# A change to a kernel

A Trainium2 kernel in Tile. Each change is traced through the code before it is run; then its result is given, and at the end why.

## The inputs

The reference program's inputs, by name, type and shape:

~~~text
x: float32 [16, 112, 256]
ctx_1024: float32 [16, 375, 256]
mask_BxS2_bf1: bool [16, 375]
mask_1x1xSxS2_ik1: int32 [1, 1, 112, 375]
g_xattn: float32 [4]
g_ffn: float32 [4]
L0_xattn_wq: float32 [256, 256]
L0_xattn_bq: float32 [256]
L0_xattn_wk: float32 [256, 256]
L0_xattn_bk: float32 [256]
L0_xattn_wv: float32 [256, 256]
L0_xattn_bv: float32 [256]
L0_xattn_ln_g: float32 [256]
L0_xattn_ln_b: float32 [256]
L0_xattn_kan_base_w: float32 [256, 256]
L0_xattn_kan_spline_w: float32 [256, 256, 8]
L0_xattn_kan_spline_scaler: float32 [256, 256]
L0_ffn_Wq: float32 [256, 256]
L0_ffn_routers: float32 [255, 256]
L0_ffn_leaf_keys: float32 [256, 256]
L0_ffn_leaf_values: float32 [256, 256]
L0_ffn_Wout_w: float32 [256, 256]
L0_ffn_Wout_b: float32 [256]
L1_xattn_Wq: float32 [1024, 256]
L1_xattn_Wkv: float32 [2048, 256]
L1_xattn_Wout: float32 [256, 1024]
L1_xattn_b_out: float32 [256]
L1_ffn_w1: float32 [8, 256, 128]
L1_ffn_b1: float32 [8, 128]
L1_ffn_w2: float32 [8, 128, 256]
L1_ffn_b2: float32 [8, 256]
L1_ffn_centroids: float32 [8, 256]
L1_ffn_w_route: float32 [8, 256]
L2_xattn_Wq: float32 [256, 256]
L2_xattn_bq: float32 [256]
L2_xattn_Wk: float32 [256, 256]
L2_xattn_bk: float32 [256]
L2_xattn_Wv: float32 [256, 256]
L2_xattn_bv: float32 [256]
L2_xattn_Wo: float32 [256, 256]
L2_xattn_bo: float32 [256]
L2_ffn_ln_w: float32 [256]
L2_ffn_Wg: float32 [256, 8]
L2_ffn_bg: float32 [8]
L2_ffn_W1a: float32 [8, 256, 1024]
L2_ffn_b1a: float32 [8, 1024]
L2_ffn_W1b: float32 [8, 256, 1024]
L2_ffn_b1b: float32 [8, 1024]
L2_ffn_W2: float32 [8, 1024, 256]
L2_ffn_b2: float32 [8, 256]
L3_xattn_Wq: float32 [256, 256]
L3_xattn_bq: float32 [256]
L3_xattn_Wk: float32 [256, 256]
L3_xattn_bk: float32 [256]
L3_xattn_Wv: float32 [256, 256]
L3_xattn_bv: float32 [256]
L3_xattn_Wo: float32 [256, 256]
L3_xattn_bo: float32 [256]
L3_ffn_w1: float32 [8, 704, 256]
L3_ffn_w2: float32 [8, 256, 704]
L3_ffn_w3: float32 [8, 704, 256]
L3_ffn_new_w1: float32 [1, 704, 256]
L3_ffn_new_w2: float32 [1, 256, 704]
L3_ffn_new_w3: float32 [1, 704, 256]
L3_ffn_gate_weight: float32 [8, 256]
L3_ffn_new_gate_weight: float32 [1, 256]
L3_ffn_gate_bias: float32 [1]
~~~

## The kernel

This version passes the check below. Parts that the changes do not touch are left out, as marked.

~~~python
from contextlib import ExitStack
import numpy as np
import concourse.bacc as bacc
import concourse.bass as bass
import concourse.tile as tile
from concourse import mybir
from concourse._compat import with_exitstack
from concourse.bass_utils import run_bass_kernel_spmd
from concourse.masks import make_identity, make_upper_triangular
F32 = mybir.dt.float32
U8 = mybir.dt.uint8
BF16 = mybir.dt.bfloat16
# ... lines 13 to 15 left out
AX = mybir.AxisListType
PSUM = bass.MemoryType.PSUM
P = 128
NB, S, KV, D = 16, 112, 375, 256
KC = 125
T = NB * S
NT = T // P
HT = NT // 2
GT = 4 * S
LN_EPS = 1e-5
MASKED = 2.0 ** 50
FMAX = 3.4028234663852886e38
# ... lines 28 to 31 left out
BK = 256
# ... lines 33 to 35 left out
_COLS = {}
def _col_layout():
    at = 0
# ... lines 39 to 43 left out
        _COLS[name] = (at, n)
        at += n
    return at
NCOL = _col_layout()
_ROWS = {}
def _row_layout():
    at = 0
# ... lines 51 to 54 left out
        _ROWS[name] = (at, n)
# ... lines 56 to 58 left out
C_M8, C_M9, C_KT, C_COS, C_SIN = 0, 64, 145, 520, 632
C_CEN = 744
NCON = 752
@with_exitstack
def flamingo_kernel(ctx, tc, a, out):
# ... lines 64 to 70 stand in the diff
    def wslot(name):
        return wpool.tile([P, 2048], F32, tag="w", name=name)
    def load_w(name, src=None):
        t = wslot(name)
        src = a[name] if src is None else src
        n = src.shape[1]
        nc.sync.dma_start(t[:, :n], src)
        return t
    def ps_pair(name):
        return psum.tile([P, 2, 512], F32, tag="s", name=name)
    def ps_pt(name):
        return psum.tile([P, 512], F32, tag="pt", name=name)
    def ps_o(name):
        return psum.tile([P, 512], F32, tag="o", name=name, bufs=1)
    def ps_mm(name):
        return psum.tile([P, 512], F32, tag="mm", name=name, bufs=1)
# ... lines 87 to 92 left out
    cols = const.tile([P, NCOL], F32, name="cols")
# ... lines 94 to 96 left out
    con = const.tile([P, NCON], F32, name="con")
# ... lines 98 to 100 left out
    hT = const.tile([P, 2, T], F32, name="hT")
    ident = const.tile([P, P], F32, name="ident")
    make_identity(nc, ident)
    ident_b = const.tile([P, P], BF16, name="ident_b")
    nc.vector.tensor_copy(ident_b, ident)
    def col(name, i=0):
        at, n = _COLS[name]
        return cols[:, at + i:at + i + 1]
    def cmat(name, k, n):
        at, _ = _COLS[name]
        return cols[:, at + k * n:at + (k + 1) * n]
# ... lines 112 to 117 stand in the diff
    nc.scalar.activation(gt, rows[:, g_at:g_at + 8], AF.Tanh)
    def g_x(i):
        return gt[:, i:i + 1]
    def g_f(i):
        return gt[:, 4 + i:5 + i]
    def inv_sqrt(pool, dst, src, eps, scale=1.0):
# ... lines 124 to 126 left out
    def to_hT(h, n0, n, scale_by=None):
# ... lines 128 to 138 left out
    def layernorm(pool, after=None, scale_by=None, keep=None):
        for half in range(2):
            n0 = half * HT
            st = pool.tile([P, HT, 6], F32, tag="st", name=f"st{half}", bufs=2)
# ... lines 143 to 162 left out
    def mm2(dst, lhs, rhs):
        for k in range(2):
            nc.tensor.matmul(dst, lhs(k), rhs(k), start=(k == 0), stop=(k == 1))
    def gated_add(pool, n, ps, g, bias):
        src = ps
        if bias is not None:
            t = pool.tile([P, D], F32, tag="oadd", name=f"oadd{n}", bufs=2)
            nc.vector.tensor_tensor(t, ps, bias, ALU.add)
            src = t
        nc.vector.scalar_tensor_tensor(x[:, n, :], src, g, x[:, n, :], ALU.mult, ALU.add)
    def context(pool, tag, b):
        cb = pool.tile([P, 2, KV], F32, tag="cb", name=f"{tag}cb{b}", bufs=2)
        nc.sync.dma_start(cb, cv[:, :, b * KV:(b + 1) * KV])
        return cb
# ... lines 177 to 193 left out
        mx = pool.tile([P, NT], F32, tag="gmx", name="gmx", bufs=1)
# ... lines 195 to 211 left out
        ps = ps_o(name)
# ... lines 213 to 215 left out
    def add_gated_biases(pool, gates, which):
        gT = pool.tile([8, T], F32, tag="gT", name="gT", bufs=1)
        for n0 in range(0, NT, 4):
            m = min(4, NT - n0)
            tp = ps_mm(f"gtp{n0}")
            for i in range(m):
                nc.tensor.transpose(tp[:8, i * P:(i + 1) * P], gates[:, n0 + i, :], ident)
            nc.scalar.copy(gT[:, n0 * P:(n0 + m) * P], tp[:8, :m * P])
        for n in range(NT):
            ps = ps_pt(f"gb{n}")
            nc.tensor.matmul(
                ps[:, :D], gT[:, n * P:(n + 1) * P], e_rows[:, which, :], start=True, stop=True
# ... lines 228 to 234 stand in the diff
        units = NB * nu
        def bank(t, name, n=1, bufs=1):
            shape = [P, 512] if n == 1 else [P, n, 512]
            return pp.tile(shape, F32, tag=t, name=f"{tag}{name}", bufs=bufs)
        made = {}
        def kv_tasks(w):
            b, un = divmod(w, nu)
            def k_part(c):
                if c == 0:
                    if un == 0:
                        made["cb", b] = context(pool, tag, b)
                    made["kT", w] = pool.tile(
                        [P, nc_, KV], F32, tag="kT", name=f"{tag}kT{w}", bufs=3
                    )
                ps = bank("mm", f"kps{w}_{c}", bufs=n_mm)
                mm2(ps[:, :KV], lambda k: wk(k, un * nc_ + c), lambda k: made["cb", b][:, k, :])
                k_out(made["kT", w][:, c, :], ps[:, :KV], c)
            def v_part(i):
                if i == 0:
                    made["v", w] = pool.tile([KC, 3, W], F32, tag="v", name=f"{tag}v{w}", bufs=3)
                ps = bank("mm", f"vps{w}_{i}", bufs=n_mm)
                mm2(ps[:KC, :W], lambda k: made["cb", b][:, k, i * KC:(i + 1) * KC],
                    lambda k: wv(k, un))
                if i == 1:
                    nc.scalar.copy(made["v", w][:, i, :], ps[:KC, :W])
                else:
                    nc.vector.tensor_copy(made["v", w][:, i, :], ps[:KC, :W])
            return [lambda c=c: k_part(c) for c in range(nc_)] + [
                lambda i=i: v_part(i) for i in range(3)]
        def q_tasks(G):
            n = qb * S
            def q_part(c):
                if c == 0:
                    made["qT", G] = pool.tile(
                        [P, nu * nc_, n], F32, tag="qT", name=f"{tag}qT{G}", bufs=2
                    )
                ps = bank("mm", f"qps{G}_{c}", bufs=n_mm)
                mm2(ps[:, :n], lambda k: wq(k, c), lambda k: hT[:, k, G * n:(G + 1) * n])
                q_out(made["qT", G][:, c, :], ps[:, :n], c, G)
            return [lambda c=c: q_part(c) for c in range(nu * nc_)]
# ... lines 275 to 291 left out
            mx = pool.tile([S, 2], F32, tag="mx", name=f"{tag}mx{w}_{p}", bufs=3)
            sums = pool.tile([S, 2], F32, tag="sums", name=f"{tag}sums{w}_{p}", bufs=3)
# ... lines 294 to 315 left out
        def by_keys(w, p):
            pe = made["pe", w, p]
            tp = bank("tp", f"tp{w}_{p}", 2)
            for j in range(2):
                for i in range(3):
                    nc.tensor.transpose(
                        tp[:KC, j, i * S:(i + 1) * S], pe[:, j, i * KC:(i + 1) * KC],
                        ident[:S, :S],
                    )
            pT = pool.tile([KC, 2, 3 * S], F32, tag="pT", name=f"{tag}pT{w}_{p}", bufs=3)
            made["pT", w, p] = pT
            if p % 2 == 0:
                nc.vector.tensor_copy(pT, tp[:KC, :, :3 * S])
            else:
                nc.scalar.copy(pT, tp[:KC, :, :3 * S])
        def values(w, p):
            if p == 0:
                made["po", w] = bank("po", f"po{w}")
            po, pT, v = made["po", w], made["pT", w, p], made["v", w]
            for i in range(3):
                for j in range(2):
                    c, p0 = where(p, j)
                    h = 2 * p + j
                    nc.tensor.matmul(
                        po[p0:p0 + hd, c * S:(c + 1) * S], v[:, i, h * hd:(h + 1) * hd],
                        pT[:, j, i * S:(i + 1) * S], start=i == 0, stop=i == 2,
                    )
            if p == 3:
                b, un = divmod(w, nu)
                late[:0] = unit_done(b, un, po, bank)
        late = []
# ... lines 347 to 349 left out
        for s in range(len(steps) + 3):
            if s < len(steps):
                w, p = steps[s]
                if p == 0:
                    if w % (nu * qb) == 0 and w + nu * qb < units:
                        late += q_tasks(w // (nu * qb) + 1)
                    if w + 1 < units:
                        late[:0] = kv_tasks(w + 1)
                scores(w, p)
            if late:
                late.pop(0)()
            if 2 <= s < len(steps) + 2:
# ... lines 362 to 570 stand in the diff
    make_upper_triangular(nc, tri_b, 1.0, diag=False)
    token_no = const.tile([P, NT], F32, name="token_no")
# ... lines 573 to 575 left out
    count = const.tile([P, P], F32, name="count")
# ... lines 577 to 584 left out
    dram = ctx.enter_context(tc.tile_pool(name="dram", bufs=1, space=bass.MemoryType.DRAM))
# ... lines 586 to 596 left out
        def small(shape, name, dt=F32, pool=pool):
# ... lines 598 to 647 left out
        one = small([P, NT, n_e], "one")
# ... lines 649 to 684 left out
        ps = ps_mm(f"{tag}slot")
# ... lines 686 to 697 left out
    def expert_blocks(pool, tag, n_e, weights, chunks, biased, ei, tok, gs, dst, scale_by=None):
# ... lines 699 to 766 left out
    def w3(t, at, n):
        return t[:, at:at + 2 * n].rearrange("p (k n) -> p k n", k=2)
    with tc.tile_pool(name="yT", bufs=1) as yTp:
        yT = yTp.tile([P, 2, T], F32, name="yT")
        wq, wk, wv, wbase = (w3(w_l0, i * 512, D) for i in range(4))
# ... lines 772 to 777 left out
        with tc.tile_pool(name="l0n", bufs=2) as pool:
            layernorm(pool)
        stage.close()
        with tc.tile_pool(name="l0x", bufs=2) as pool:
# ... lines 782 to 826 left out
            for b0 in range(0, NB, 4):
                for c in range(2):
                    tp = ps_pt(f"ytp{b0}_{c}")
                    for i in range(4):
                        nc.tensor.transpose(
                            tp[:, i * S:(i + 1) * S], y[:, b0 + i, c * P:(c + 1) * P], ident[:S, :S]
                        )
                    nc.vector.tensor_scalar(
                        yT[:, c, b0 * S:(b0 + 4) * S], tp[:, :GT], col("lng", c), col("lnb", c),
# ... lines 836 to 841 stand in the diff
                yb = yT[:, :, t0:t0 + 256]
                def add_terms(src, w, first, last):
                    for i in range(2):
                        for c in range(2):
                            nc.tensor.matmul(
                                acc[:, i, :D], src[:, c, i * P:(i + 1) * P], w(c),
# ... lines 848 to 852 left out
                for j in range(8):
# ... lines 854 to 866 left out
                    sp = pool.tile([P, 2, 256], F32, tag="sp", name=f"sp{t0}_{j}", bufs=3)
                    nc.vector.tensor_tensor(sp, s2, s1, ALU.subtract)
# ... lines 869 to 874 stand in the diff
        all3[n] = dram.tile([E3, *one], F32, name=f"all_{n}")
        for e in range(E3):
            tc.keep_in_program_order(
                nc.gpsimd.dma_start(all3[n][e], a[n][e] if e < 8 else a["new_" + n])
            )
    wq, wr, wl, wo = (w3(w_l0f, i * 512, D) for i in range(4))
    w_l1x = [load_w(n) for n in ("w_l1q", "w_l1k", "w_l1v", "w_l1o")]
    with tc.tile_pool(name="l0f", bufs=1) as pool:
        layernorm(pool)
        for half in range(2):
            qT = pool.tile([P, 2, HT * P], F32, tag="qT", name=f"fq{half}")
            gl = pool.tile([P, HT, 2 * P], F32, tag="gl", name=f"gl{half}")
            gr = pool.tile([P, HT, 2 * P], F32, tag="gr", name=f"gr{half}")
# ... lines 888 to 926 left out
            for s0 in range(0, HT * P, GT):
                for c in range(2):
                    ps = ps_mm(f"frp{half}_{s0}_{c}")
                    mm2(ps[:, :GT], lambda k: wl[:, k, c * P:(c + 1) * P],
                        lambda k: lT[:, k, s0:s0 + GT])
                    nc.vector.tensor_copy(rT[:, c, s0:s0 + GT], ps[:, :GT])
            for n in range(HT):
# ... lines 934 to 939 stand in the diff
    with tc.tile_pool(name="l1x", bufs=2) as pool, tc.tile_pool(
        name="a1ps", bufs=1, space=PSUM
    ) as pp:
        wq, wk, wv = (w.rearrange("p (k n) -> p k n", k=2) for w in w_l1x[:3])
        wo = w_l1x[3].rearrange("p (k n) -> p k n", k=8)
        def mask1(b):
            mu = pool.tile([S, KV], U8, tag="mu", name=f"mu{b}", bufs=2)
            nc.sync.dma_start(mu, a["mask1"][b].partition_broadcast(S))
            nm = pool.tile([S, KV], F32, tag="nm", name=f"nm{b}", bufs=2)
            nc.vector.tensor_scalar(nm, mu, -FMAX, FMAX, ALU.mult, ALU.add)
            return nm
        def q_out1(dst, ps, c, G):
            if c % 2:
                nc.scalar.activation(dst, ps, AF.Copy, scale=-0.125)
            else:
                nc.vector.tensor_scalar(dst, ps, -0.125, None, ALU.mult)
        def k_out1(dst, ps, c):
            if c % 2:
# ... lines 958 to 963 stand in the diff
            if b % 4 == 0 and un == 0:
                oT1[G] = pool.tile([P, 8, GT], F32, tag="oT", name=f"a1oT{G}", bufs=2)
            nc.scalar.copy(
                oT1[G][:, 4 * un:4 * un + 4, (b % 4) * S:(b % 4 + 1) * S],
                po[:, :4 * S].rearrange("p (c t) -> p c t", c=4),
            )
            def tile_of(n):
                ps = bank("mm", f"ops{n}", bufs=3)
                at = 0
                while at < P:
                    G_, c0 = divmod(n * P + at, GT)
                    m = min(P - at, GT - c0)
                    for k in range(8):
                        nc.tensor.matmul(
                            ps[at:at + m, :D], oT1[G_][:, k, c0:c0 + m], wo[:, k, :],
                            start=k == 0, stop=k == 7,
                        )
                    at += m
                gated_add(pool, n, ps[:, :D], g_x(1), row("bo1"))
            return [lambda n=n: tile_of(n) for n in range(NT)
                    if un == 1 and b * S < (n + 1) * P <= (b + 1) * S]
        attention8(
# ... lines 986 to 997 stand in the diff
            for n in range(HT):
                j_ = pool.tile([P, D], F32, tag="junk", name=f"junk{half}_{n}")
                at = half * HT + n
# ... lines 1001 to 1019 left out
        both = pool.tile([P, NT, 16], F32, name="both", bufs=1)
# ... lines 1021 to 1030 left out
        for e in range(E1):
            for t0, tn in BLOCKS:
# ... lines 1033 to 1035 left out
                nc.scalar.activation(hid[:, :tn], ps[:, :tn], AF.Gelu, bias=col("b1", e))
                for i in range(tn // P):
                    n = t0 // P + i
                    po = ps_pt(f"e1o{e}_{n}")
                    nc.tensor.matmul(
# ... lines 1041 to 1101 stand in the diff
                ss = pool.tile([P, HT], F32, tag="ss", name=f"ss{half}")
                for n in range(HT):
                    j_ = pool.tile([P, D], F32, tag="junk", name=f"junk2{half}_{n}")
# ... lines 1105 to 1119 left out
            two = pool.tile([P, NT, E2], F32, name="two", bufs=1)
            nc.vector.tensor_scalar(two, rk, 1.5, None, ALU.is_lt)
            gates = softmax_of(pool, lg, two, E2, g_f(2))
            ei, tok, gs = dispatch(pool, keep, "d2", rk, gates, E2)
# ... lines 1124 to 1129 stand in the diff
            ts = []
# ... lines 1131 to 1134 left out
            bias = biases.tile([P, 2, 1, 8], F32, tag="bias", name=f"bias2_{b}")
# ... lines 1136 to 1139 left out
        with tc.tile_pool(name="l2f", bufs=2) as pool:
# ... lines 1141 to 1143 left out
                store2, "lnw",
# ... lines 1145 to 1160 stand in the diff
        at = _COLS["bqP"][0]
        nc.vector.tensor_tensor(bqs, cols[:, at:at + 2], cols[:, at + 2:at + 4], ALU.add)
        m3i = pool.tile([S, KV], I32, name="m3i", bufs=1)
        nc.gpsimd.dma_start(m3i, a["mask3"])
        off = pool.tile([S, KV], F32, name="off", bufs=1)
        nc.vector.tensor_copy(off, m3i)
        least = pool.tile([S, 1], F32, name="least", bufs=1)
# ... lines 1168 to 1174 stand in the diff
            )
# ... lines 1176 to 1201 stand in the diff
            layernorm(pool, keep=hx)
# ... lines 1203 to 1216 left out
            two = pool.tile([P, NT, E3], F32, name="two", bufs=1)
# ... lines 1218 to 1233 left out
        with tc.tile_pool(name="l3f", bufs=2) as pool:
# ... lines 1235 to 1262 left out
    con = np.zeros((P, NCON), np.float32)
    for at, n in ((C_M8, 8), (C_M9, 9)):
# ... lines 1265 to 1269 left out
    cos, sin = np.cos(ang).astype(np.float32), np.sin(ang).astype(np.float32)
# ... lines 1271 to 1301 left out
    rot = _rotated()
    wq, wk = g["L2_xattn_Wq"].T, g["L2_xattn_Wk"].T
    bq, bk = g["L2_xattn_bq"], g["L2_xattn_bk"]
# ... lines 1305 to 1323 left out
    cols = {
        "bq0": _columns(g["L0_xattn_bq"]), "bk0": _columns(g["L0_xattn_bk"]),
        "lng": _columns(g["L0_xattn_ln_g"]), "lnb": _columns(g["L0_xattn_ln_b"]),
        "b1": _columns(g["L1_ffn_b1"]),
        "bqA": _columns(_in_slots(bq, bq)), "bqB": _columns(_in_slots(bq[rot], bq[rot])),
        "bkC": _columns(_in_slots(bk, bk[rot])),
# ... lines 1330 to 1349 left out
    arrays, args = {}, {}
    for name, v in _lay_out(inputs).items():
        arrays[f"in_{name}"] = v
        args[name] = nc.dram_tensor(
            f"in_{name}", v.shape, mybir.dt.from_np(v.dtype), kind="ExternalInput"
        ).ap()
# ... lines 1356 to 1360 left out
~~~

## The check

Each version is built for the chip and then run in the instruction-level simulator with its race detector on. The run must end, and the outputs must be finite and agree with the reference within bounds. A version can fail by a data race, a semaphore race, a deadlock, NaN or inf, wrong values, a read of memory that it has not written, or a refusal by the build. The simulator fills memory that was never written with NaN and refuses most reads of bytes that still belong to an earlier tile. Tile gives a tile its slot at its first write; tiles of one tag take their slots in the order in which the code first writes them, while other ready work may be reordered; a deadlock over slots is found when the kernel is built.

## Change 1, to the kernel above

~~~diff
--- before.py
+++ after.py
@@ -64,7 +64,7 @@
     nc = tc.nc
     const = ctx.enter_context(tc.tile_pool(name="const", bufs=1))
     wpool = ctx.enter_context(tc.tile_pool(name="wpool", bufs=6))
-    stage = ExitStack()
+    stage, kv_stage = ExitStack(), ExitStack()
     psum = None
     def banks(tag):
         return tc.tile_pool(name=f"{tag}ps", bufs=2, space=PSUM)
@@ -112,6 +112,15 @@
     def row(name, parts=P):
         at, n = _ROWS[name]
         return rows[:parts, at:at + n]
+    b2x = const.tile([P, 2, 2], F32, name="b2x")
+    qk_at = [_COLS[n][0] for n in ("bqA", "bkC")]
+    for h in range(8):
+        for i in range(2):
+            p0 = 32 * (h % 4)
+            nc.scalar.dma_start(
+                b2x[16 * h:16 * h + 16, i, :],
+                a["cols"][p0:p0 + 16, qk_at[i] + h // 4:qk_at[i] + 4:2],
+            )
     psum = stage.enter_context(banks("l0"))
     gt = const.tile([P, 8], F32, name="gt")
     g_at = _ROWS["gx"][0]
@@ -228,7 +237,7 @@
             )
             nc.vector.tensor_tensor(x[:, n, :], ps[:, :D], x[:, n, :], ALU.add)
     def attention8(pool, pp, tag, hd, nu, qb, wq, wk, wv, q_out, k_out, unit_done, n_sc, n_mm,
-                   mask_of=None):
+                   mask_of=None, beside=()):
         hc = P // hd
         nc_ = 8 // hc
         W = 8 * hd
@@ -362,209 +371,209 @@
                 by_keys(*steps[s - 2])
             if late:
                 late.pop(0)()
+            if s < len(beside):
+                beside[s]()
             if s >= 3:
                 values(*steps[s - 3])
             if late and (len(late) > 6 or s >= len(steps)):
                 late.pop(0)()
         for t in late:
             t()
-    ROUNDS = [(0, 3), (3, 6), (6, 8)]
-    def attention16(pool, pp, tag, q_out, k_done, wq, wk, wv, wo, bk, bv_at, bias, g,
-                    nm=None, maskT=None):
-        H = 8
-        units = 2 * NB
-        def bank(t, name, n=1):
-            shape = [P, 512] if n == 1 else [P, n, 512]
-            return pp.tile(shape, F32, tag=t, name=f"{tag}{name}")
+    def to_slots(dst, src):
+        for h in range(8):
+            p0 = 32 * (h % 4)
+            nc.sync.dma_start(dst[p0:p0 + 16, h // 4::2, :], src[16 * h:16 * h + 16, :, :])
+    half_on = [(r // 16) * 16 + (r + 8) % 16 for r in range(32)]
+    def rotary(pool, tag, dst, src, cos, sin, sign):
+        rot = pool.tile(list(src.shape), F32, tag="rot", name=f"rot{tag}", bufs=1)
+        nc.vector.stream_shuffle(rot, src, half_on)
+        nc.vector.scalar_tensor_tensor(rot, rot, sign, sin, ALU.mult, ALU.mult)
+        nc.vector.scalar_tensor_tensor(dst, src, sign, cos, ALU.mult, ALU.mult)
+        nc.vector.tensor_tensor(dst, dst, rot, ALU.add)
+    def kv_store(tag):
+        k = dram.tile([NB, P, 2, KV], F32, name=f"{tag}ks")
+        v = dram.tile([NB, KC, 3, 512], F32, name=f"{tag}vs")
+        return k, v
+    def keys_and_values(pool, tag, wk, wv, bk, store):
+        ks, vs = store
+        vts = [pool.tile([KC, 3, 16, 32], F32, name=f"{tag}v{i}", bufs=1) for i in range(2)]
+        for t in vts:
+            nc.gpsimd.memset(t, 1.0)
+        for b in range(NB):
+            cb = context(pool, tag, b)
+            kc = pool.tile([P, 2, KV], F32, tag="kc", name=f"{tag}kc{b}", bufs=2)
+            for c in range(2):
+                ps = ps_pt(f"{tag}kps{b}_{c}")
+                mm2(ps[:, :KV], lambda k: wk(k, c), lambda k: cb[:, k, :])
+                nc.scalar.activation(kc[:, c, :], ps[:, :KV], AF.Identity, bias=bk[:, c:c + 1])
+            nc.sync.dma_start(ks[b], kc)
+            vt = vts[b % 2]
+            for i0, n in ((0, 2), (2, 1)):
+                ps = ps_o(f"{tag}vps{b}_{i0}") if n == 2 else ps_mm(f"{tag}vps{b}_{i0}")
+                for i in range(n):
+                    mm2(ps[:KC, i * D:(i + 1) * D],
+                        lambda k: cb[:, k, (i0 + i) * KC:(i0 + i + 1) * KC], wv)
+                nc.scalar.copy(
+                    vt[:, i0:i0 + n, :, :16],
+                    ps[:KC, :n * D].rearrange("p (i h e) -> p i h e", i=n, h=16),
+                )
+            nc.sync.dma_start(vs[b], vt.rearrange("p i h e -> p i (h e)"))
+    def queries(pool, tag, wq, q_out, bufs):
+        qT = pool.tile([P, 4, T], F32, name=f"{tag}qT", bufs=1)
+        nc.gpsimd.memset(qT, 0.0)
+        def group(G):
+            qc = pool.tile([P, 2, GT], F32, tag="qc", name=f"{tag}qc{G}", bufs=bufs)
+            ps = ps_pair(f"{tag}qps{G}")
+            for c in range(2):
+                mm2(ps[:, c, :GT], lambda k: wq(k, c), lambda k: hT[:, k, G * GT:(G + 1) * GT])
+            rest = q_out(qc, ps, G)
+            def finish():
+                if rest is not None:
+                    rest()
+                to_slots(qT[:, :, G * GT:(G + 1) * GT], qc)
+            if bufs == 4:
+                return finish
+            finish()
+            return lambda: None
+        return qT, [group(G) for G in range(4)]
+    def attention16(pool, pp, tag, qT, finish_q, store, nm=None, maskT=None):
+        ks, vs = store
+        units = 4 * NB
+        oT = hT
         def fixed(shape, name, n, fill):
             ts = [pool.tile(shape, F32, name=f"{tag}{name}{i}", bufs=1) for i in range(n)]
             for t in ts:
                 nc.vector.memset(t, fill)
             return ts
         kTs = fixed([P, 4, KV], "kT", 3, 1.0)
-        qTs = fixed([P, 4, GT], "qT", 2, 0.0)
-        vs = fixed([KC, 3, 16, 32], "v", 3, 1.0)
-        mxs = fixed([S, H, 32], "mx", 2, 0.0)
+        mxs = fixed([S, 4, 32], "mx", 3, 0.0)
+        mi = pp.tile([P, 512], F32, name=f"{tag}mi", bufs=1)
+        M_MX, M_PO, M_OD, M_OT = 0, S, 2 * S, 2 * S + P
+        tiles = {}
+        def mm(*args, **kw):
+            tc.keep_in_program_order(nc.tensor.matmul(*args, **kw))
+        def tr(*args):
+            tc.keep_in_program_order(nc.tensor.transpose(*args))
+        def load(b):
+            to_slots(kTs[b % 3], ks[b])
+            tiles["v", b] = pool.tile([KC, 3, 512], F32, tag="v", name=f"{tag}v{b}", bufs=3)
+            nc.sync.dma_start(tiles["v", b], vs[b])
+        def cols_of(b):
+            return slice(b * S, (b + 1) * S)
+        def scores(u):
+            b, gr = divmod(u, 4)
+            kT, mx = kTs[b % 3], mxs[u % 3]
+            sc = pp.tile([P, 4, 512], F32, tag="sS", name=f"{tag}sc{u}", bufs=1)
+            for j in range(4):
+                p0 = 32 * j
+                mm(sc[:S, j, :KV], qT[p0:p0 + 32, gr, cols_of(b)], kT[p0:p0 + 32, gr, :],
+                   start=True, stop=True)
+            if nm is None:
+                nc.vector.tensor_reduce(mx[:, :, 16], sc[:S, :, :KV], AX.X, ALU.min)
+            else:
+                for j in range(4):
+                    ms = pool.tile([S, KV], F32, tag="ms", name=f"{tag}ms{u}_{j}", bufs=2)
+                    nc.vector.tensor_tensor_reduce(
+                        ms, sc[:S, j, :KV], nm, 1.0, FMAX, ALU.add, ALU.min, mx[:, j, 16:17]
+                    )
+        def maxima(u):
+            b, gr = divmod(u, 4)
+            tr(mi[:, M_MX:M_MX + S], mxs[u % 3].rearrange("p h r -> p (h r)"), ident[:S, :S])
+            qa = pool.tile([P, S], F32, tag="qa", name=f"{tag}qa{u}", bufs=3)
+            nc.vector.tensor_tensor(
+                qa, mi[:, M_MX:M_MX + S], qT[:, gr, cols_of(b)], ALU.subtract
+            )
+            tiles["qa", u] = qa
+        def by_keys(r):
+            heads = range(3 * r, min(3 * r + 3, 4 * units))
+            n = len(heads)
+            st = pp.tile([P, 3, 512], F32, tag="sT", name=f"{tag}st{r}", bufs=1)
+            if maskT is not None:
+                for i in range(n):
+                    mm(st[:KC, i, :3 * S], ident_b[:KC, :KC], maskT, start=True, stop=False)
+            for c in range(3):
+                for i, h in enumerate(heads):
+                    kT, qa, p0 = kTs[h // 16 % 3], tiles["qa", h // 4], 32 * (h % 4)
+                    mm(st[:KC, i, c * S:(c + 1) * S],
+                       kT[p0:p0 + 32, h // 4 % 4, c * KC:(c + 1) * KC], qa[p0:p0 + 32, :],
+                       start=maskT is None, stop=maskT is None or c == 2)
+            pT = pool.tile([KC, 3, 3 * S], F32, tag="pT", name=f"{tag}pT{r}", bufs=4)
+            nc.scalar.activation(pT[:, :n, :], st[:KC, :n, :3 * S], AF.Exp)
+            tiles["pT", r] = pT
+        def values(u):
+            v = tiles["v", u // 4]
+            for c in range(3):
+                for h in range(4 * u, 4 * u + 4):
+                    p0, hb = 32 * (h % 4), h % 16
+                    mm(mi[p0:p0 + 32, M_PO:M_PO + S], v[:, c, 32 * hb:32 * hb + 32],
+                       tiles["pT", h // 3][:, h % 3, c * S:(c + 1) * S],
+                       start=c == 0, stop=c == 2)
+            od = pool.tile([P, S], F32, tag="od", name=f"{tag}od{u}", bufs=2)
+            nc.scalar.copy(od, mi[:, M_PO:M_PO + S])
+            tiles["od", u] = od
+        def by_queries(u):
+            tr(mi[:S, M_OD:M_OD + P], tiles["od", u], ident)
+        def normalise(u):
+            p3 = mi[:S, M_OD:M_OD + P].rearrange("p (h r) -> p h r", h=4)
+            sums = pool.tile([S, 4], F32, tag="sums", name=f"{tag}sums{u}", bufs=2)
+            nc.vector.reciprocal(sums, p3[:, :, 16])
+            if u % 2 == 0:
+                tiles["o", u // 2] = pool.tile([S, P], F32, tag="o", name=f"{tag}o{u}", bufs=2)
+            o = tiles["o", u // 2][:, u % 2 * 64:u % 2 * 64 + 64]
+            nc.vector.tensor_tensor(
+                o.rearrange("p (h e) -> p h e", h=4), p3[:, :, :16],
+                sums.unsqueeze(2).to_broadcast([S, 4, 16]), ALU.mult,
+            )
+        def by_rows(w):
+            b, c = divmod(w, 2)
+            tr(mi[:, M_OT:M_OT + S], tiles["o", w], ident[:S, :S])
+            nc.scalar.copy(oT[:, c, cols_of(b)], mi[:, M_OT:M_OT + S])
+        rounds = {}
+        for r in range(-(-4 * units // 3)):
+            k, i = divmod(r, 4)
+            rounds[3 * k + (2, 3, 4, 4)[i], (1, 0, 0, 1)[i]] = r
+        finish_q[0]()
+        for b in range(2):
+            load(b)
+        for s in range(units + 6):
+            b = s // 4
+            if s % 16 == 4 and s < 52:
+                finish_q[s // 16 + 1]()
+            if s < units:
+                scores(s)
+            if (s, 0) in rounds:
+                by_keys(rounds[s, 0])
+            if s >= 6 and s % 2 == 0:
+                by_rows(s // 2 - 3)
+            if 4 <= s < units + 4:
+                values(s - 4)
+            if (s, 1) in rounds:
+                by_keys(rounds[s, 1])
+            if 4 <= s < units + 4:
+                by_queries(s - 4)
+            if 1 <= s < units + 1:
+                maxima(s - 1)
+            if 4 <= s < units + 4:
+                normalise(s - 4)
+            if s % 4 == 2 and b + 2 < NB:
+                load(b + 2)
+    def outcome(pool, tag, wo, bv_at, bias, g):
         bvc = pool.tile([P, 2], F32, name=f"{tag}bvc", bufs=1)
         nc.sync.dma_start(bvc, a["rows"][bv_at:bv_at + D].rearrange("(c p) -> p c", p=P))
-        ps = bank("mm", "bias")
-        mm2(ps[:, :D], lambda k: bvc[:, k:k + 1].to_broadcast([P, P]), wo)
+        ps = ps_mm(f"{tag}bias")
+        mm2(ps[:, :D], lambda k: bvc[:, k:k + 1].to_broadcast([P, P]), lambda k: wo[:, k, :])
         brow = pool.tile([P, D], F32, name=f"{tag}brow", bufs=1)
         nc.vector.tensor_tensor(brow, ps[:, :D], row(bias), ALU.add)
-        def to_slots(dst, src):
-            for h in range(8):
-                p0 = 32 * (h % 4)
-                nc.sync.dma_start(dst[p0:p0 + 16, h // 4::2, :], src[16 * h:16 * h + 16, :, :])
-        def k_tasks(b):
-            held = {}
-            def k_part(c):
-                if c == 0:
-                    held["cb"] = context(pool, tag, b)
-                    held["kc"] = pool.tile([P, 2, KV], F32, tag="kc", name=f"{tag}kc{b}", bufs=1)
-                ps = bank("mm", f"kps{b}_{c}")
-                mm2(ps[:, :KV], lambda k: wk(k, c), lambda k: held["cb"][:, k, :])
-                nc.scalar.activation(
-                    held["kc"][:, c, :], ps[:, :KV], AF.Identity, bias=bk[:, c:c + 1]
-                )
-                if c == 1:
-                    to_slots(kTs[b % 3], k_done(b, held["kc"]))
-            def v_part(i):
-                ps = bank("mm", f"vps{b}_{i}")
-                mm2(ps[:KC, :D], lambda k: held["cb"][:, k, i * KC:(i + 1) * KC], wv)
-                nc.scalar.copy(
-                    vs[b % 3][:, i, :, :16], ps[:KC, :D].rearrange("p (h e) -> p h e", h=16)
-                )
-            return [lambda c=c: k_part(c) for c in range(2)] + [
-                lambda i=i: v_part(i) for i in range(3)]
-        def q_tasks(G):
-            qc = {}
-            def q_part(c):
-                if c == 0:
-                    qc[0] = pool.tile([P, 2, GT], F32, tag="qc", name=f"{tag}qc{G}", bufs=1)
-                ps = bank("mm", f"qps{G}_{c}")
-                mm2(ps[:, :GT], lambda k: wq(k, c), lambda k: hT[:, k, G * GT:(G + 1) * GT])
-                q_out(qc[0][:, c, :], ps[:, :GT], c, G)
-                if c == 1:
-                    to_slots(qTs[G % 2], qc[0])
-            return [lambda c=c: q_part(c) for c in range(2)]
-        oTs = {}
-        def o_tasks(b):
-            def tile_of(n):
-                ps = bank("mm", f"ops{n}")
-                t0 = n * P
-                at = 0
-                while at < P:
-                    G, c0 = divmod(t0 + at, GT)
-                    m = min(P - at, GT - c0)
-                    mm2(ps[at:at + m, :D], lambda k: oTs[G][:, k, c0:c0 + m], wo)
-                    at += m
-                gated_add(pool, n, ps[:, :D], g, brow)
-            return [lambda n=n: tile_of(n) for n in range(NT)
-                    if b * S < (n + 1) * P <= (b + 1) * S]
-        tiles = {}
-        def heads(u, r):
-            for j, hh in enumerate(range(*ROUNDS[r])):
-                gg, i = divmod(hh, 4)
-                yield j, hh, 2 * (u % 2) + gg, 32 * i
-        def scores(u, r):
-            b = u // 2
-            qs = slice((b % 4) * S, (b % 4 + 1) * S)
-            qT, kT, mx = qTs[(b // 4) % 2], kTs[b % 3], mxs[u % 2]
-            sc = bank("sS", f"sc{u}_{r}", 3)
-            h0, h1 = ROUNDS[r]
-            for j, hh, gr, p0 in heads(u, r):
-                nc.tensor.matmul(
-                    sc[:S, j, :KV], qT[p0:p0 + 32, gr, qs], kT[p0:p0 + 32, gr, :],
-                    start=True, stop=True,
-                )
-            if nm is None:
-                nc.vector.tensor_reduce(
-                    mx[:, h0:h1, 16], sc[:S, :h1 - h0, :KV], AX.X, ALU.min
-                )
-            else:
-                for j, hh, gr, p0 in heads(u, r):
-                    ms = pool.tile([S, KV], F32, tag="ms", name=f"{tag}ms{u}_{hh}", bufs=2)
-                    nc.vector.tensor_tensor_reduce(
-                        ms, sc[:S, j, :KV], nm, 1.0, FMAX, ALU.add, ALU.min, mx[:, hh, 16:17]
-                    )
-            if r == 2:
-                mf = mx.rearrange("p h r -> p (h r)")
-                for gg in range(2):
-                    nc.tensor.transpose(
-                        sc[:, 2, gg * S:(gg + 1) * S], mf[:, gg * P:(gg + 1) * P], ident[:S, :S]
-                    )
-                qa = pool.tile([P, 2, S], F32, tag="qa", name=f"{tag}qa{u}", bufs=2)
-                half = 2 * (u % 2)
-                nc.vector.tensor_tensor(
-                    qa, sc[:, 2, :2 * S].rearrange("p (g t) -> p g t", g=2),
-                    qT[:, half:half + 2, qs], ALU.subtract,
-                )
-                tiles["qa", u] = qa
-        def by_keys(u, r):
-            b = u // 2
-            kT, qa = kTs[b % 3], tiles["qa", u]
-            if r == 0:
-                tiles["pT", u] = pool.tile(
-                    [KC, H, 3 * S], F32, tag="pT", name=f"{tag}pT{u}", bufs=2
-                )
-            st = bank("sT", f"st{u}_{r}", 3)
-            h0, h1 = ROUNDS[r]
-            if maskT is not None:
-                for j, hh, gr, p0 in heads(u, r):
-                    nc.tensor.matmul(
-                        st[:KC, j, :3 * S], ident_b[:KC, :KC], maskT, start=True, stop=False
-                    )
-            for c in range(3):
-                for j, hh, gr, p0 in heads(u, r):
-                    nc.tensor.matmul(
-                        st[:KC, j, c * S:(c + 1) * S],
-                        kT[p0:p0 + 32, gr, c * KC:(c + 1) * KC], qa[p0:p0 + 32, gr % 2, :],
-                        start=maskT is None, stop=maskT is None or c == 2,
-                    )
-            nc.scalar.activation(
-                tiles["pT", u][:, h0:h1, :], st[:KC, :h1 - h0, :3 * S], AF.Exp
-            )
-        def values(u, r):
-            b = u // 2
-            if u % 2 == 0 and r == 0:
-                tiles["po", b] = bank("po", f"po{b}")
-            po, pT, v = tiles["po", b], tiles["pT", u], vs[b % 3]
-            for c in range(3):
-                for j, hh, gr, p0 in heads(u, r):
-                    nc.tensor.matmul(
-                        po[p0:p0 + 32, gr * S:(gr + 1) * S], v[:, c, 4 * gr + p0 // 32, :],
-                        pT[:, hh, c * S:(c + 1) * S], start=c == 0, stop=c == 2,
-                    )
-        def normalise(b):
-            po = tiles["po", b]
-            od = pool.tile([P, 4, S], F32, tag="od", name=f"{tag}od{b}", bufs=1)
-            nc.scalar.copy(od, po[:, :4 * S].rearrange("p (g t) -> p g t", g=4))
-            for gr in range(4):
-                nc.tensor.transpose(po[:S, gr * P:(gr + 1) * P], od[:, gr, :], ident)
-            p3 = po[:S, :].rearrange("p (h r) -> p h r", h=16)
-            sums = pool.tile([S, 16], F32, tag="sums", name=f"{tag}sums{b}", bufs=2)
-            nc.vector.reciprocal(sums, p3[:, :, 16])
-            o = pool.tile([S, D], F32, tag="o", name=f"{tag}o{b}", bufs=1)
-            nc.vector.tensor_tensor(
-                o.rearrange("p (h e) -> p h e", h=16), p3[:, :, :16],
-                sums.unsqueeze(2).to_broadcast([S, 16, 16]), ALU.mult,
-            )
-            for c in range(2):
-                nc.tensor.transpose(
-                    po[:, c * S:(c + 1) * S], o[:, c * P:(c + 1) * P], ident[:S, :S]
-                )
-            G = b // 4
-            if b % 4 == 0:
-                oTs[G] = pool.tile([P, 2, GT], F32, tag="oT", name=f"{tag}oT{G}", bufs=2)
-            nc.scalar.copy(
-                oTs[G][:, :, (b % 4) * S:(b % 4 + 1) * S],
-                po[:, :2 * S].rearrange("p (c t) -> p c t", c=2),
-            )
-        for t in k_tasks(0) + q_tasks(0):
-            t()
-        late = []
-        for u in range(units + 1):
-            if u % 2 == 0 and u < units:
-                b = u // 2
-                late += k_tasks(b + 1) if b + 1 < NB else []
-                late += q_tasks(b // 4 + 1) if b % 4 == 3 and b + 1 < NB else []
-            for r in range(3):
-                if u < units:
-                    scores(u, r)
-                if u > 0:
-                    by_keys(u - 1, r)
-                if u > 0 and r > 0:
-                    values(u - 1, r - 1)
-                for _ in range(2):
-                    if late:
-                        late.pop(0)()
-            if u > 0:
-                values(u - 1, 2)
-                if u % 2 == 0:
-                    normalise(u // 2 - 1)
-                    late = o_tasks(u // 2 - 1) + late
-        for t in late:
-            t()
+        for n0 in range(0, NT, 4):
+            m = min(4, NT - n0)
+            ps = ps_pair(f"{tag}ops{n0}").rearrange("p i (j d) -> p (i j) d", j=2)[:, :m, :]
+            for i in range(m):
+                mm2(ps[:, i, :], lambda k: hT[:, k, (n0 + i) * P:(n0 + i + 1) * P],
+                    lambda k: wo[:, k, :])
+            t = pool.tile([P, m, D], F32, tag="oadd", name=f"{tag}oadd{n0}", bufs=2)
+            nc.vector.tensor_tensor(t, ps, brow.unsqueeze(1).to_broadcast([P, m, D]), ALU.add)
+            xs = x[:, n0:n0 + m, :]
+            nc.vector.scalar_tensor_tensor(xs, t, g, xs, ALU.mult, ALU.add)
     ones_b = const.tile([P, P], BF16, name="ones_b")
     nc.vector.memset(ones_b, 1.0)
     tri_b = const.tile([P, P], BF16, name="tri_b")
@@ -836,6 +845,7 @@
                         ALU.mult, ALU.add,
                     )
         w_l0f = load_w("w_l0f")
+        kv_at = kv_stage.enter_context(tc.tile_pool(name="kv2", bufs=2, side="right"))
         with tc.tile_pool(name="kan", bufs=2) as pool:
             for t0 in range(0, T, 256):
                 acc = ps_pair(f"kan{t0}")
@@ -869,6 +879,20 @@
                     add_terms(sp, lambda c: w_sp[c][:, j * D:(j + 1) * D], False, j == 7)
                 for i in range(2):
                     gated_add(pool, t0 // P + i, acc[:, i, :D], g_x(0), None)
+    wkv = kv_at.tile([P, 1536], F32, name="wkv2", bufs=1)
+    nc.sync.dma_start(wkv, a["w_l2b"][:, :1536])
+    wks = kv_at.tile([P, 2, D], F32, name="wk2s", bufs=1)
+    nc.gpsimd.tensor_copy(
+        wks.rearrange("p k (h e) -> p k h e", h=16),
+        wkv[:, :1024].rearrange("p (k h r) -> p k h r", k=2, h=16)[:, :, :, :16],
+    )
+    wv2 = w3(wkv, 1024, D)
+    store_kv2 = kv_store("a2")
+    kr_store = dram.tile([NB, P, 2, KV], F32, name="krs")
+    keys_and_values(
+        kv_at, "k2", lambda k, c: wks[:, k, c * P:(c + 1) * P], lambda k: wv2[:, k, :],
+        b2x[:, 1, :], store_kv2,
+    )
     all3 = {}
     for n in ("w1", "w3", "w2"):
         one = a["new_" + n].shape
@@ -934,6 +958,7 @@
                 ps = ps_pt(f"fop{half}_{n}")
                 mm2(ps[:, :D], lambda k: rT[:, k, n * P:(n + 1) * P], lambda k: wo[:, k, :])
                 gated_add(pool, half * HT + n, ps[:, :D], g_f(0), row("bo0"))
+    kv_stage.close()
     with tc.tile_pool(name="l1n", bufs=2) as pool:
         layernorm(pool)
     stage.close()
@@ -958,6 +983,29 @@
                 nc.scalar.copy(dst, ps)
             else:
                 nc.vector.tensor_copy(dst, ps)
+        def key_rotations(pool):
+            tabs = pool.tile([P, 2, KV], F32, name="tabs", bufs=1)
+            for h in range(8):
+                for i in range(2):
+                    nc.scalar.dma_start(
+                        tabs[16 * h:16 * h + 16, i, :],
+                        a["con"][16 * i:16 * i + 16, C_KT:C_KT + KV],
+                    )
+            held = {}
+            def start(b, c):
+                held[b, c] = pool.tile([P, KV], F32, tag="kraw", name=f"kraw{b}_{c}", bufs=2)
+                nc.sync.dma_start(held[b, c], store_kv2[0][b, :, c, :])
+            def turn(b, c):
+                k = held[b, c]
+                rotary(pool, f"k{b}_{c}", k, k, tabs[:, 0, :], tabs[:, 1, :], 1.0)
+                nc.sync.dma_start(kr_store[b, :, c, :], k)
+            todo, halves = [], [(b, c) for b in range(NB) for c in range(2)]
+            start(*halves[0])
+            for i, h in enumerate(halves):
+                ahead = halves[i + 1:i + 2]
+                todo += [lambda ahead=ahead: [start(*n) for n in ahead], lambda: None,
+                         lambda h=h: turn(*h), lambda: None]
+            return todo
         oT1 = {}
         def unit_done1(b, un, po, bank):
             G = b // 4
@@ -986,12 +1034,13 @@
             pool, pp, "a1", 64, 2, 2, lambda k, c: wq[:, k, c * P:(c + 1) * P],
             lambda k, c: wk[:, k, c * P:(c + 1) * P],
             lambda k, un: wv[:, k, un * 512:(un + 1) * 512],
-            q_out1, k_out1, unit_done1, 1, 3, mask1,
+            q_out1, k_out1, unit_done1, 1, 3, mask1, key_rotations(pool),
         )
     psum = stage.enter_context(banks("l1f"))
     w1 = load_w("w_l1e1").rearrange("p (e k n) -> p e k n", e=E1, k=2)
     w2 = load_w("w_l1e2").rearrange("p (e n) -> p e n", e=E1)
-    w_l2x = [load_w(n) for n in ("w_l2a", "w_l2b")]
+    w_l2a = load_w("w_l2a")
+    w_l2o = load_w("w_l2o", a["w_l2b"][:, 1536:])
     with tc.tile_pool(name="l1f", bufs=2) as pool:
         hn = pool.tile([P, NT], F32, name="hn", bufs=1)
         def norms(h, half):
@@ -1041,61 +1090,39 @@
                         po[:, :D], hid[:, i * P:(i + 1) * P], w2[:, e, :], start=True, stop=True
                     )
                     gated_add(pool, n, po[:, :D], gates[:, n, e:e + 1], None)
-    wqA = w_l2x[0][:, :1024].rearrange("p (k h r) -> p k h r", k=2, h=16)
-    wkC = w_l2x[1][:, :1024].rearrange("p (k h r) -> p k h r", k=2, h=16)
-    wv, wo = (w3(w_l2x[1], 1024 + i * 512, D) for i in range(2))
-    with tc.tile_pool(name="l2n", bufs=2) as pool:
-        layernorm(pool)
-    stage.close()
-    with tc.tile_pool(name="l2x", bufs=2) as pool, tc.tile_pool(
-        name="a2ps", bufs=1, space=PSUM
-    ) as pp:
-        tabs = pool.tile([P, 2, KV], F32, name="tabs", bufs=1)
-        b2x = pool.tile([P, 2, 2], F32, name="b2x", bufs=1)
-        qk_at = [_COLS[n][0] for n in ("bqA", "bkC")]
-        for h in range(8):
-            for i in range(2):
-                nc.scalar.dma_start(
-                    tabs[16 * h:16 * h + 16, i, :], a["con"][16 * i:16 * i + 16, C_KT:C_KT + KV]
+    wqA = w_l2a[:, :1024].rearrange("p (k h r) -> p k h r", k=2, h=16)
+    wo = w3(w_l2o, 0, D)
+    with tc.tile_pool(name="l2x", bufs=2) as pool:
+        wqs = pool.tile([P, 2, D], F32, name="wq2s", bufs=1)
+        nc.vector.tensor_copy(
+            wqs.rearrange("p k (h e) -> p k h e", h=16), wqA[:, :, :, :16]
+        )
+        def q_out2(qc, ps, G):
+            for c in range(2):
+                nc.scalar.activation(
+                    qc[:, c, :], ps[:, c, :GT], AF.Identity, bias=b2x[:, 0, c:c + 1]
                 )
-                p0 = 32 * (h % 4)
-                nc.scalar.dma_start(
-                    b2x[16 * h:16 * h + 16, i, :],
-                    a["cols"][p0:p0 + 16, qk_at[i] + h // 4:qk_at[i] + 4:2],
-                )
-        wqs, wks = (pool.tile([P, 2, D], F32, name=n, bufs=1) for n in ("wq2s", "wk2s"))
-        for dst, src in ((wqs, wqA), (wks, wkC)):
-            nc.vector.tensor_copy(
-                dst.rearrange("p k (h e) -> p k h e", h=16), src[:, :, :, :16]
-            )
-        half_on = [(r // 16) * 16 + (r + 8) % 16 for r in range(32)]
-        def rotary(tag, dst, src, cos, sin, sign):
-            rot = pool.tile(list(src.shape), F32, tag="rot", name=f"rot{tag}", bufs=1)
-            nc.vector.stream_shuffle(rot, src, half_on)
-            nc.vector.scalar_tensor_tensor(rot, rot, sign, sin, ALU.mult, ALU.mult)
-            nc.vector.scalar_tensor_tensor(dst, src, sign, cos, ALU.mult, ALU.mult)
-            nc.vector.tensor_tensor(dst, dst, rot, ALU.add)
-        def q_out2(dst, ps, c, G):
-            qb = pool.tile([P, GT], F32, tag="qb", name=f"qb{G}_{c}", bufs=1)
-            nc.scalar.activation(qb, ps, AF.Identity, bias=b2x[:, 0, c:c + 1])
             cos, sin = (
-                con[:, at:at + S].unsqueeze(1).to_broadcast([P, 4, S]) for at in (C_COS, C_SIN)
-            )
-            four = [t.rearrange("p (b t) -> p b t", b=4) for t in (dst, qb)]
-            rotary(f"q{G}_{c}", *four, cos, sin, -1.0)
-        def k_done2(b, kc):
-            kr = pool.tile([P, 2, KV], F32, tag="kr", name=f"kr{b}", bufs=1)
-            for c in range(2):
-                rotary(f"k{b}_{c}", kr[:, c, :], kc[:, c, :], tabs[:, 0, :], tabs[:, 1, :], 1.0)
-            return kr
-        attention16(
-            pool, pp, "a2", q_out2, k_done2,
-            lambda k, c: wqs[:, k, c * P:(c + 1) * P],
-            lambda k, c: wks[:, k, c * P:(c + 1) * P],
-            lambda k: wv[:, k, :], lambda k: wo[:, k, :], b2x[:, 1, :],
-            _ROWS["bv2"][0], "bo2", g_x(2),
-        )
+                con[:, at:at + S].unsqueeze(1).to_broadcast([P, 4, S])
+                for at in (C_COS, C_SIN)
+            )
+            def rest():
+                for c in range(2):
+                    four = qc[:, c, :].rearrange("p (b t) -> p b t", b=4)
+                    rotary(pool, f"q{G}_{c}", four, four, cos, sin, -1.0)
+            return rest
+        with tc.tile_pool(name="l2n", bufs=2, side="right") as ln:
+            layernorm(ln)
+        qT, finish_q = queries(
+            pool, "a2", lambda k, c: wqs[:, k, c * P:(c + 1) * P], q_out2, 4
+        )
+        stage.close()
+        with tc.tile_pool(name="a2ps", bufs=1, space=PSUM) as pp:
+            attention16(pool, pp, "a2", qT, finish_q, (kr_store, store_kv2[1]))
     psum = stage.enter_context(banks("l2f"))
+    with tc.tile_pool(name="l2o", bufs=2) as pool:
+        outcome(pool, "a2", wo, _ROWS["bv2"][0], "bo2", g_x(2))
+    kv_at = kv_stage.enter_context(tc.tile_pool(name="kv3", bufs=2, side="right"))
     with tc.tile_pool(name="l2k", bufs=1) as keep:
         with tc.tile_pool(name="l2r", bufs=2) as pool:
             def rms(h, half):
@@ -1124,6 +1151,14 @@
             add_gated_biases(pool, gates, 1)
             for n in range(NT):
                 nc.sync.dma_start(store2[1][n * P:(n + 1) * P, :], x[:, n, :])
+        wkv = kv_at.tile([P, 1024], F32, name="wkv3", bufs=1)
+        nc.sync.dma_start(wkv, a["w_l3"][:, 1024:])
+        wk3, wv3 = (w3(wkv, i * 512, D) for i in range(2))
+        store_kv3 = kv_store("a3")
+        keys_and_values(
+            kv_at, "k3", lambda k, c: wk3[:, k, c * P:(c + 1) * P], lambda k: wv3[:, k, :],
+            cols[:, _COLS["bk3"][0]:_COLS["bk3"][0] + 2], store_kv3,
+        )
         b_at = _COLS["b1a"][0]
         b_src = a["cols"][:, b_at:b_at + 128].rearrange("p (j e f) -> p j e f", j=2, e=E2)
         def weights2(e, b):
@@ -1145,16 +1180,10 @@
             )
         for n in range(NT):
             nc.sync.dma_start(x[:, n, :], store2[1][n * P:(n + 1) * P, :])
-    w_l3 = load_w("w_l3")
-    wq = w3(w_l3, 0, 512)
-    wk, wv = (w3(w_l3, 1024 + i * 512, D) for i in range(2))
+    kv_stage.close()
+    wq = w3(load_w("w_l3q", a["w_l3"][:, :1024]), 0, 512)
     wo = w3(load_w("w_l3o"), 0, D)
-    with tc.tile_pool(name="l3n", bufs=2) as pool:
-        layernorm(pool)
-    stage.close()
-    with tc.tile_pool(name="l3x", bufs=2) as pool, tc.tile_pool(
-        name="a3ps", bufs=1, space=PSUM
-    ) as pp:
+    with tc.tile_pool(name="l3x", bufs=2) as pool:
         wqs = pool.tile([P, 2, D], F32, name="wqs", bufs=1)
         nc.vector.tensor_tensor(wqs, wq[:, :, :D], wq[:, :, D:], ALU.add)
         bqs = pool.tile([P, 2], F32, name="bqs", bufs=1)
@@ -1168,7 +1197,7 @@
         nc.vector.tensor_reduce(least, off, AX.X, ALU.min)
         nc.vector.tensor_scalar(off, off, least, None, ALU.is_gt)
         maskT = pool.tile([KC, 3 * S], BF16, name="maskT", bufs=1)
-        ps = pp.tile([P, 512], F32, tag="mm", name="m3ps")
+        ps = ps_o("m3ps")
         for c in range(3):
             nc.tensor.transpose(
                 ps[:KC, c * S:(c + 1) * S], off[:, c * KC:(c + 1) * KC], ident[:S, :S]
@@ -1176,26 +1205,31 @@
         nc.vector.tensor_scalar(maskT, ps[:KC, :3 * S], -MASKED, None, ALU.mult)
         nc.vector.tensor_scalar(off, off, MASKED, None, ALU.mult)
         nc.vector.tensor_scalar(least, least, 0.0, None, ALU.is_equal)
-        ps = pp.tile([P, 512], F32, tag="mm", name="z3ps")
+        ps = ps_mm("z3ps")
         nc.tensor.matmul(
             ps[:, :S], least.to_broadcast([S, P]), ident[:S, :S], start=True, stop=True
         )
         some = pool.tile([P, S], F32, name="some", bufs=1)
         nc.vector.tensor_scalar(some, ps[:, :S], -0.25, None, ALU.mult)
-        def q_out3(dst, ps, c, G):
-            nc.vector.scalar_tensor_tensor(
-                dst.rearrange("p (b t) -> p b t", b=4), ps.rearrange("p (b t) -> p b t", b=4),
-                bqs[:, c:c + 1], some.unsqueeze(1).to_broadcast([P, 4, S]), ALU.add, ALU.mult,
-            )
-        bk = cols[:, _COLS["bk3"][0]:_COLS["bk3"][0] + 2]
-        attention16(
-            pool, pp, "a3", q_out3, lambda b, kc: kc,
-            lambda k, c: wqs[:, k, c * P:(c + 1) * P],
-            lambda k, c: wk[:, k, c * P:(c + 1) * P],
-            lambda k: wv[:, k, :], lambda k: wo[:, k, :], bk,
-            _ROWS["bv3"][0], "bo3", g_x(3), off, maskT,
-        )
+        def q_out3(qc, ps, G):
+            for c in range(2):
+                nc.vector.scalar_tensor_tensor(
+                    qc[:, c, :].rearrange("p (b t) -> p b t", b=4),
+                    ps[:, c, :GT].rearrange("p (b t) -> p b t", b=4),
+                    bqs[:, c:c + 1], some.unsqueeze(1).to_broadcast([P, 4, S]),
+                    ALU.add, ALU.mult,
+                )
+        with tc.tile_pool(name="l3n", bufs=2, side="right") as ln:
+            layernorm(ln)
+        qT, finish_q = queries(
+            pool, "a3", lambda k, c: wqs[:, k, c * P:(c + 1) * P], q_out3, 2
+        )
+        stage.close()
+        with tc.tile_pool(name="a3ps", bufs=1, space=PSUM) as pp:
+            attention16(pool, pp, "a3", qT, finish_q, store_kv3, off, maskT)
     psum = stage.enter_context(banks("l3f"))
+    with tc.tile_pool(name="l3o", bufs=2) as pool:
+        outcome(pool, "a3", wo, _ROWS["bv3"][0], "bo3", g_x(3))
     with tc.tile_pool(name="l3k", bufs=1) as keep:
         with tc.tile_pool(name="l3r", bufs=2) as pool:
             hx = pool.tile([P, NT, D], F32, name="hx", bufs=1)
~~~

### Trace

1. Hunks, in order.
   - `kv_stage` is a second ExitStack.
   - `b2x` [P,2,2] moves to `const`, filled by scalar DMAs from `a["cols"]`.
   - `attention8` gains `beside`, called once per step.
   - `attention16` is rewritten around DRAM key/value stores. `qT` is [P,4,1792]. PSUM is `sS` (4 banks), `sT` (3) and `mi` (1). `to_slots`, `rotary`, `kv_store`, `keys_and_values`, `queries` and `outcome` are new or moved.
   - `kv2` (side right) opens before `kan`; after the layer-0 attention, layer-2 keys and values go to `store_kv2`. It closes after `l0f`.
   - `key_rotations` runs inside `l1x`, filling `kr_store`.
   - `w_l2b` is split into `wkv2` and `w_l2o`. Layer 2 uses `queries`, `attention16`, `outcome`.
   - `kv3` opens for layer-3 keys and values; layer 3 is rewired likewise, and `m3ps`/`z3ps` come from `ps_o`/`ps_mm`.

2. PSUM budget. `sS` 4 + `sT` 3 + `mi` 1 = 8 banks, with `stage.close()` run just before each `a2ps`/`a3ps`. The general pool holds `s` 2×2, `pt` 2, `o` 1, `mm` 1 = 8. `keys_and_values`, `queries` and `m3ps` all run while that pool is open. The `finish` closures called after the close touch only SBUF, since `q_out2` has already emitted its PSUM reads.

3. Is the shared `mi` bank laid out and flagged correctly? Columns are 0–111 (maxima), 112–223 (po), 224–351 (od), 352–463 (oT), below 512. `values` holds an open group in each quadrant over c=0..2. By the Trainium skill's PSUM page, a start clears the whole bank on the quadrants written, so a transpose between c=0 and c=2 would destroy a partial sum. All matmuls and transposes here go through `tc.keep_in_program_order`, and `values` emits its 12 matmuls with nothing else in between. The four heads of one c use different quadrants. The groups stay intact. Reads of `mi` by VectorE and ScalarE against TensorE writes share one tile, so Tile orders that bank.

4. Row tiles in one bank. `scores` writes bank j from row tile 32j. `by_keys` writes bank i from head h, and over c the same bank keeps the same p0. The mask matmul spans all rows, then c=0,1,2 accumulate with start=False. `sT` has one buffer, so the next round with another p0 waits for the Exp. No two partial row tiles meet in one bank within a round.

5. The round schedule. r=0 (heads 0–2) at step 2 slot 1; r=1 (3–5) step 3 slot 0; r=2 (6–8) step 4 slot 0; r=3 (9–11) step 4 slot 1; r=4 step 5 slot 1. Keys (3k+2,1),(3k+3,0),(3k+4,0),(3k+4,1) never collide. `maxima(u)` is at step u+1: unit 2 needs step 3, and r=2 runs at 4. `values(1)` at step 5 needs rounds 1 and 2, done by 4. `values(3)` at step 7 needs rounds 4 and 5, done by 6. At the end, 256 heads give 86 rounds; r=85 holds only head 255, n=1, at step 66; `values(63)` runs at 67 and `by_rows(31)` at 68 of 0..69. Every output column pair is written.

6. Slots under that order. `pT` has 4 buffers: r=4 at step 5 reuses r=0, last read by `values(0)` at 4; r=5 at 6 reuses r=1, last read by `values(1)` at 5; r=6 at 7 reuses r=2, read by `values(2)` at 6. `qa` has 3: `qa(3)` at step 4 follows r=1 at step 3; `qa(6)` at 7 follows r=5 at 6. `o` has 2: tile w+2 is first written at step 2w+8, after `by_rows(w)` at 2w+6.

7. Does `load` stall for ever? At s=6, `load(3)` wants the slot of `v` 0, but `values(3)`, its last reader, is emitted at step 7. So a DMA is emitted before the reader that frees its slot. What must pass for step 7? `scores(7)` uses batch 1, r=6 and r=7 use qa 4 and 5, and `values(3)` uses `v` 0 and pT 4 and 5. None needs a later sync-queue DMA; batch 3 is needed at step 12, and the next `finish_q` at 20. The DMA waits alone and is freed. In general `load(b+2)` at 4b+2 waits only for `values(4b-1)` at 4b+3. There is no cycle. For `kTs`, the last reader of batch b-1 is a round at step 4b+2 or earlier, ahead of the load in program order.

8. Head mapping and padding. `to_slots` puts source partitions 16h, column c into slot 32(h%4), group h//4+2c, which is head h+8c. `values` takes v column block `h % 16`, the same numbering. The queries' padding is 0, the keys' padding 1, and `mxs` carries the minimum at row 16, so `qa` is the negated query with the minimum in its row 16. `v` padding 1.0 is stored to DRAM with the rest, giving the sum at index 16. These agree with `p3[:, :, 16]`.

9. Reusing `hT` as `oT`. All four `group(G)` matmuls are emitted inside `queries` before `by_rows(0)`. The write-after-read is in program order on one tracked tile, and `outcome` reads it before the next layernorm. Closed.

10. `finish_q`: index 0 before the loop, then s=4, 20, 36 give 1, 2, 3. Group 1 is first used at unit 16, group 3 at unit 48. Layer 2 has 4 `qc` buffers for the 4 deferred closures. In-place `rotary` saves the shuffled source in `rot` before `dst` is overwritten, and the remaining operations are elementwise on identical patterns.

11. `beside`: 32 halves × 4 = 128 entries. Units 32 × 4 values of p suggest 128 steps, so the loop runs 131 trips; the line building `steps` is left out. `start(i+1)` comes before `turn(i)`, so two `kraw` buffers are live, matching bufs=2. All of `kr_store` is written before layer 2 loads it.

12. Weights and outputs. `w_l2b` splits 0:1024 keys, 1024:1536 values, 1536: output, matching the old offsets. `w_l3` splits at 1024. Slot count in `wpool` is unchanged. `outcome` views `ps_pair` as four 256-column pieces, m=4,4,4,2, two complete groups per bank in sequence, with operands ready together. In `keys_and_values` the n=2 piece fills exactly 512 columns. No GpSimd operand lies in PSUM, and no DMA touches it.

13. Space. `l1x` grows by 3000+3000+1500 = 7500 B. Its visible tiles come to roughly 100 KB or more, with `wpool` at 49,152 B and `x`/`hT` at 14,336 B each; the const rows and some pool tiles are left out, so the total cannot be formed. `kv3` adds 4096+6000+6000+12,288 = 28,384 B beside the layer-2 experts, likewise not summable. In the attention pools, about 102 KB plus the constants leaves room. Right-side pools open and close without crossing each other in the printed lines.

14. Weighing. No certain fault appears. The riskiest new accesses are the shared `mi` bank, closed by `tc.keep_in_program_order(nc.tensor.matmul(*args, **kw))`, and the `v` slot taken before its last reader, closed because `values(4b-1)` needs nothing behind that DMA. The remaining doubt is SBUF space in `l1x` or beside `kv3`. The forecast is a pass.

Verdict before the run: it passes the check (chance of passing: 79 in 100).

### Result

The version passed the check.

## Why change 1 passed

A near version failed with a data race:

~~~text
PsumBankConflict: PSUM bank conflict (core 0): PE WRITE(a2st0_11087) and the earlier PE WRITE(a2st0_11087) both use PSUM bank 5, partitions 0-31, and nothing orders them: the earlier instruction is PE instruction #4564 and engine PE is only synchronized with PE instructions through #4559. PSUM collision: two Tensor Engine matmuls from different row tiles (stationary operands at SBUF partitions 0 and 32, tiling mode 32x128) write the same PSUM bank quadrant (partitions 0-124 and 0-124) without ordering. The PE array runs different row tiles of one tiling mode concurrently; on trn2 this is NRT error 1004 (PSUM_COLLISION) at 4 or more fp32 columns per matmul and silently wrong sums at 1-2 colum [cut]
~~~

From that version to this one (the hunks that bear on the fault; 7 others are left out):

~~~diff
--- before.py
+++ after.py
@@ -482,34 +485,28 @@
             )
             tiles["qa", u] = qa
-        def slot(j, c):
-            at = (j - c) % 4 * S
-            return slice(at, at + S)
-        def by_keys(u):
-            b, gr = divmod(u, 4)
-            kT, qa = kTs[b % 3], tiles["qa", u]
-            st = pp.tile([P, 3, 512], F32, tag="sT", name=f"{tag}st{u}", bufs=1)
+        def by_keys(r):
+            heads = range(3 * r, min(3 * r + 3, 4 * units))
+            n = len(heads)
+            st = pp.tile([P, 3, 512], F32, tag="sT", name=f"{tag}st{r}", bufs=1)
             if maskT is not None:
-                for c in range(3):
-                    mm(st[:KC, c, :4 * S].rearrange("p (h t) -> p h t", h=4), ident_b[:KC, :KC],
-                       maskT[:, c * S:(c + 1) * S].unsqueeze(1).to_broadcast([KC, 4, S]),
-                       start=True, stop=False)
-            for t in range(4):
-                for c in range(3):
-                    j = (t + c) % 4
-                    p0 = 32 * j
-                    mm(st[:KC, c, slot(j, c)], kT[p0:p0 + 32, gr, c * KC:(c + 1) * KC],
-                       qa[p0:p0 + 32, :], start=maskT is None, stop=maskT is None or t == 3)
-            pT = pool.tile([KC, 3, 4 * S], F32, tag="pT", name=f"{tag}pT{u}", bufs=2)
-            nc.scalar.activation(pT, st[:KC, :, :4 * S], AF.Exp)
-            tiles["pT", u] = pT
+                for i in range(n):
+                    mm(st[:KC, i, :3 * S], ident_b[:KC, :KC], maskT, start=True, stop=False)
+            for c in range(3):
+                for i, h in enumerate(heads):
+                    kT, qa, p0 = kTs[h // 16 % 3], tiles["qa", h // 4], 32 * (h % 4)
+                    mm(st[:KC, i, c * S:(c + 1) * S],
+                       kT[p0:p0 + 32, h // 4 % 4, c * KC:(c + 1) * KC], qa[p0:p0 + 32, :],
+                       start=maskT is None, stop=maskT is None or c == 2)
+            pT = pool.tile([KC, 3, 3 * S], F32, tag="pT", name=f"{tag}pT{r}", bufs=4)
+            nc.scalar.activation(pT[:, :n, :], st[:KC, :n, :3 * S], AF.Exp)
+            tiles["pT", r] = pT
         def values(u):
-            b, gr = divmod(u, 4)
-            pT, v = tiles["pT", u], tiles["v", b]
+            v = tiles["v", u // 4]
             for c in range(3):
-                for j in range(4):
-                    p0 = 32 * j
-                    h = 4 * gr + j
-                    mm(mi[p0:p0 + 32, M_PO:M_PO + S], v[:, c, 32 * h:32 * h + 32],
-                       pT[:, c, slot(j, c)], start=c == 0, stop=c == 2)
+                for h in range(4 * u, 4 * u + 4):
+                    p0, hb = 32 * (h % 4), h % 16
+                    mm(mi[p0:p0 + 32, M_PO:M_PO + S], v[:, c, 32 * hb:32 * hb + 32],
+                       tiles["pT", h // 3][:, h % 3, c * S:(c + 1) * S],
+                       start=c == 0, stop=c == 2)
             od = pool.tile([P, S], F32, tag="od", name=f"{tag}od{u}", bufs=2)
             nc.scalar.copy(od, mi[:, M_PO:M_PO + S])
~~~

The easiest break is two TensorE row tiles in one `sT` bank. The PSUM skill page states that different row tiles may not write one bank at the same time. It also reports error 1004, or silently wrong sums at 1-2 columns; the message gives the same rule.

In the near version `by_keys` picked the bank by c and ran `j = (t + c) % 4` with `p0 = 32 * j`. Bank 0 of a tile therefore took heads 0, 1, 2, 3 in turn, with stationary operands at partitions 0, 32, 64, 96. The message names two writes of `a2st0` from partitions 0 and 32. It does not say which c they belong to: each c takes both row tiles into its one bank, for c=0 at t=0 and t=1. `mm` keeps issue order, and that does not order row tiles.

The passing version writes `st[:KC, i, c * S:(c + 1) * S]`, where i follows the head. All three chunks of a bank then share `p0 = 32 * (h % 4)`. Three heads fill three banks, hence the 86 rounds. Between rounds bank i changes row tile, but `tag="sT"` has `bufs=1`, so the next tile waits for the `AF.Exp` that reads the last one. `scores` is safe in the same way: bank j always takes row tile 32j.

The mask matmul has 125 rows, and its Exp-separated neighbours are ordered likewise. Inside one round its 125 rows and the heads' 32 are not one tiling mode, and the message's rule is for row tiles of one tiling mode; a chip is not run.

The trace in hindsight. The forecast was right. Step 4 decided it: "over c the same bank keeps the same p0", with the Exp between rounds. Steps 5 and 6 hold: 86 rounds, the last at step 66 with head 255 alone, and each `pT`, `qa` and `o` slot last read before its reuse. Step 7's `load` slot doubt is settled by the build and run. Step 13 left the SBUF totals open because const rows and pool tiles are left out, and step 11 took the step count from an unseen `steps` line; the result settles that the space fits. Step 4 passed over the order of the mask matmul against row tiles with "spans all rows".

To carry over. When small-K matmuls are repacked into PSUM banks, list for each bank the stationary start partitions that write it between two evacuations; more than one row tile of one tiling mode per bank and quadrant needs a wait or an explicit drain, because TensorE issue order does not order row tiles of one tiling mode.
